# A change to a kernel

A Trainium2 kernel in raw Bass. Each change is traced through the code before it is run; then its result is given, and at the end why.

## The inputs

The reference program's inputs, by name, type and shape:

~~~text
x: float32 [16, 256, 256]
ctx_1024: float32 [16, 256, 256]
mask_BxS2_bk0: bool [16, 256]
mask_1x1xSxS2_ik0: int32 [1, 1, 256, 256]
g_xattn: float32 [4]
g_ffn: float32 [4]
L0_xattn_ln_x_g: float32 [256]
L0_xattn_ln_x_b: float32 [256]
L0_xattn_ln_l_g: float32 [256]
L0_xattn_ln_l_b: float32 [256]
L0_xattn_Wq: float32 [256, 1024]
L0_xattn_Wkv: float32 [256, 2048]
L0_xattn_Wout: float32 [1024, 256]
L0_xattn_ln_o_g: float32 [256]
L0_xattn_ln_o_b: float32 [256]
L0_ffn_Wq: float32 [256, 256]
L0_ffn_bq: float32 [256]
L0_ffn_Wk: float32 [256, 256]
L0_ffn_bk: float32 [256]
L0_ffn_Wv: float32 [256, 256]
L0_ffn_bv: float32 [256]
L0_ffn_Wp: float32 [256, 256]
L0_ffn_bp: float32 [256]
L0_ffn_Wr: float32 [15, 256]
L0_ffn_br: float32 [15]
L0_ffn_Ws: float32 [2, 256]
L0_ffn_bs: float32 [2]
L0_ffn_temperature: float32 [16, 1, 1]
L0_ffn_query_embedding: float32 [16, 1, 16]
L1_xattn_W_out: float32 [256, 256]
L1_xattn_b_out: float32 [256]
L1_ffn_gate_w: float32 [256, 32]
L1_ffn_shared_gate_w: float32 [256, 512]
L1_ffn_shared_up_w: float32 [256, 512]
L1_ffn_shared_down_w: float32 [512, 256]
L1_ffn_routed_gate_w: float32 [32, 256, 512]
L1_ffn_routed_up_w: float32 [32, 256, 512]
L1_ffn_routed_down_w: float32 [32, 512, 256]
L2_xattn_w_sim: float32 [768]
L2_xattn_b_sim: float32 [1]
L2_xattn_W_qv: float32 [1024, 256]
L2_xattn_b_qv: float32 [256]
L2_ffn_Win: float32 [256, 64]
L2_ffn_bin_: float32 [64]
L2_ffn_W1: float32 [64, 16]
L2_ffn_b1: float32 [64, 16]
L2_ffn_W2: float32 [64, 16]
L2_ffn_b2: float32 [64]
L2_ffn_Wout: float32 [64, 256]
L2_ffn_bout: float32 [256]
L3_xattn_w_out: float32 [256, 256]
L3_xattn_b_out: float32 [256]
L3_ffn_router_w: float32 [32, 256]
L3_ffn_router_bias: float32 [32]
L3_ffn_gate_w: float32 [32, 128, 256]
L3_ffn_up_w: float32 [32, 128, 256]
L3_ffn_down_w: float32 [32, 256, 128]
L3_ffn_sgate_w: float32 [512, 256]
L3_ffn_sup_w: float32 [512, 256]
L3_ffn_sdown_w: float32 [256, 512]
~~~

## The kernel

This version passes the check below. Parts that the changes do not touch are left out, as marked.

~~~python
from contextlib import ExitStack
import concourse.bass as bass
from concourse import mybir
P = 128
F32 = mybir.dt.float32
BF16 = mybir.dt.bfloat16
F16 = mybir.dt.float16
I32 = mybir.dt.int32
U32 = mybir.dt.uint32
U8 = mybir.dt.uint8
ALU = mybir.AluOpType
ACT = mybir.ActivationFunctionType
AX = mybir.AxisListType
EPS = 1e-5
FLT_MAX = 3.4028234663852886e38
BIG = 99972459978862329856.0
HEADS = 16
EXPERTS = 32
HD = 16
SLOT = 32
RING = 3
ACCS = 2
# ... lines 23 to 27 left out
    def slot(self, name):
        return self.n[name] % self.slots
    def full(self, name):
        return self.full_sem[self.slot(name)]
    def taken(self, name):
        return self.taken_sem[self.slot(name)]
    def count(self, name):
        return self.n[name] // self.slots + 1
    def wait_room(self, pe, name):
        if self.count(name) > 1:
            pe.wait_ge(self.taken(name), self.count(name) - 1)
    def wait_full(self, eng, name):
        eng.wait_ge(self.full(name), self.count(name))
    def wait_taken(self, eng, name):
        eng.wait_ge(self.taken(name), self.count(name))
class Stage(ExitStack):
    def __init__(self):
        super().__init__()
        self.used = []
def chain(eng, sem, asked=None, given=None):
    def link(ins):
        link.made += 1
        ins.then_inc(sem, 1)
        eng.wait_ge(sem, link.made)
    link.made = 0
    link.asked, link.root_asked, link.root_given = 0, asked, given
    return link
# ... lines 55 to 57 left out
def build(nc, a, out, B, stages):
    T = 2 * B
    D = 256
    C = D // P
    top = ExitStack()
    with top:
        def sb(ctx, name, shape, dt=F32):
            return ctx.enter_context(nc.sbuf_tensor(name, shape, dt))
        def sem(ctx, name):
            made = ctx.enter_context(nc.semaphore(name))
            ctx.used.append(made.num)
            return made
        x_all = sb(top, "x_all", [P, T, D])
        ident = sb(top, "ident", [P, P])
        gates = sb(top, "gates", [P, 8])
        base = sb(top, "base", [P, 32])
        rstd = sb(top, "rstd", [P, 32])
        minus_half = sb(top, "minus_half", [P, 32])
        ring = top.enter_context(nc.psum_tensor("ring", [P, RING, 1024], F32))
        acc = top.enter_context(nc.psum_tensor("acc", [P, ACCS, 512], F32))
        e_iota = sb(top, "e_iota", [P, EXPERTS])
        ones = sb(top, "ones", [P, P], BF16)
        earlier = sb(top, "earlier", [P, P], BF16)
        def rotations(ctx, tag, ring_order, acc_order):
            full = [sem(ctx, f"{tag}_ring_full{i}") for i in range(RING)]
            taken = [sem(ctx, f"{tag}_ring_taken{i}") for i in range(RING)]
            afull = [sem(ctx, f"{tag}_acc_full{i}") for i in range(ACCS)]
            ataken = [sem(ctx, f"{tag}_acc_taken{i}") for i in range(ACCS)]
            return Rotation(ring_order, RING, full, taken), Rotation(acc_order, ACCS, afull, ataken)
# ... lines 87 to 91 left out
        def open_block(ctx):
            if ctx.used:
                ctx.callback(start_over, ctx.used)
            return ctx.enter_context(nc.Block())
# ... lines 96 to 101 left out
                def s_(name, shape, dt=F32):
                    return sb(ctx, f"{tag}_{name}", shape, dt)
# ... lines 104 to 125 left out
                    self.rows = nc.dram_tensor(f"{tag}_rows", (T * P, D), F32, kind="Internal").ap()
                self.turned = nc.dram_tensor(f"{tag}_turned", (P, C, T * P), F32, kind="Internal").ap()
                self.results = nc.dram_tensor(f"{tag}_results", (self.NB * P, D), F32, kind="Internal").ap()
# ... lines 129 to 135 left out
        def route_choose(dve, link, r, b, topped, chosen):
            K = r.K
# ... lines 138 to 158 left out
        def route_count(pe, r, b, bank):
            for t in range(2):
                pe.matmul(bank[:, EXPERTS * t:EXPERTS * t + EXPERTS], earlier[:], r.pairs[:, t, :], start=True, stop=False, skip_group_check=True)
                ins = pe.matmul(bank[:, EXPERTS * t:EXPERTS * t + EXPERTS], ones[:], r.so_far[:, 2 * b + t, :], start=False, stop=True,
                                skip_group_check=True)
            return ins
        def route_count_taken(dve, r, b, bank, bank_taken, count):
            K = r.K
            dve.tensor_tensor(r.work[:], r.chosen[:, :, 2 * b:2 * b + 2, :],
                              bank[:, 0:2 * EXPERTS].rearrange("p (t e) -> p t e", t=2).unsqueeze(1).to_broadcast([P, K, 2, EXPERTS]),
                              ALU.mult).then_inc(bank_taken, 1)
            dve.wait_ge(bank_taken, count)
        def route_rank(dve, link, r, b):
# ... lines 172 to 178 stand in the diff
        ws = shared_w[:].rearrange("p c n -> p (c n)")
        xt = [shared_x[:, g, :].rearrange("p (c n) -> p c n", c=C) for g in range(2)]
        if "A" in stages:
            with ExitStack() as ph:
# ... lines 183 to 185 left out
# ... lines 186 to 192 stand in the diff
# ... lines 193 to 195 left out
                rows = sb(ph, "a_rows", [P, 5, D])
# ... lines 197 to 206 left out
                wide_p = sb(ph, "a_wide_p", [P, 4, 2, 512])
# ... lines 208 to 278 left out
                with Stage() as ctx:
# ... lines 280 to 343 left out
                    def wbank(name):
                        s = wr.slot(name)
                        return ring[:, 2, 512 * s:512 * s + 512] if s < 2 else acc[:, 0, :]
# ... lines 347 to 350 left out
                    def _(sp):
# ... lines 352 to 368 left out
                        for i in range(B + 2):
# ... lines 370 to 381 left out
                            if on(c0):
# ... lines 383 to 385 left out
                                sp.dma_start(rb.rows.rearrange("(b t p) d -> b p t d", t=2, p=P)[c0], heads[:]).then_inc(e_rows_stored, 16)
# ... lines 387 to 394 left out
                            if i == 2:
# ... lines 396 to 402 stand in the diff
                        sp.wait_ge(e_rows_stored, 16 * B)
                        sp.wait_ge(cells_cleared, 16 * cleared)
                    @block.gpsimd
                    def _(pool):
                        def root(k, norm, count):
                            pool.wait_ge(asked[k], count)
                            pool.tensor_tensor(norm[3][:], norm[2][:], minus_half[:, 0:2], ALU.pow).then_inc(given[k], 1)
# ... lines 410 to 996 left out
                    def _(dve):
# ... lines 998 to 1008 left out
                        def norm_give(norm, k, count, src, dst):
                            dve.wait_ge(given[k], count)
                            for t in range(2):
                                ins = dve.tensor_scalar(dst(t), src(t), norm[1][:, t, 0:1], norm[3][:, t:t + 1], ALU.subtract, ALU.mult)
                            return ins
                        def add_bias(b, row):
                            for t in range(2):
                                ins = dve.tensor_tensor(xb(b, t), xb(b, t), row, ALU.add)
                            link(ins)
                        def mask_scores(w, u, t):
                            for j in range(2):
# ... lines 1020 to 1026 stand in the diff
                            dve.reciprocal(w_inv[:, t, 2 * u:2 * u + 2], row_sum[:, t, 2 * u:2 * u + 2]).then_inc(inverted, 1)
# ... lines 1028 to 1307 left out
        def expert_layer(r, HW, gate, w_experts, first, early, finish):
            K, NB, tag = r.K, r.NB, r.tag
            E, G, I = EXPERTS, T // 4, HW // P
            WN = w_experts.shape[2]
            WB, XB, YB = (4 if K == 1 else 8), 4, 8
# ... lines 1313 to 1316 left out
            with ExitStack() as ph:
                def s_(name, shape, dt=F32):
                    return sb(ph, f"{tag}_{name}", shape, dt)
# ... lines 1320 to 1351 left out
                WS = WN - D if finish else WN
# ... lines 1353 to 1369 left out
                with Stage() as ctx:
# ... lines 1371 to 1502 left out
                        def rows(u):
                            pe.wait_ge(loaded[u % XB], 16 * (u // XB + 1))
                            rg.wait_room(pe, ("x", u))
                            for c in range(C):
                                ins = pe.transpose(ring[:, rg.slot(("x", u)), c * P:(c + 1) * P], xg[:, u % XB, c * P:(c + 1) * P], ident[:])
                            ins.then_inc(rg.full(("x", u)), 1)
# ... lines 1509 to 1555 left out
                        def shared_silu(n):
                            name = ("sgu", n // 4, n % 4)
                            rg.wait_full(act, name)
                            if n >= 4 * first + 2:
                                rg.wait_taken(act, ("sgu", (n - 2) // 4, (n - 2) % 4))
                            act.activation(shared_sil[:, n % 2, :], ring[:, rg.slot(name), 0:512], ACT.Silu).then_inc(shared_silued, 1)
                        for n in range(4 * first, 4 * early):
                            shared_silu(n)
                        def put_rows(u):
                            ac.wait_full(act, ("y", u))
                            if u >= XB:
                                act.wait_ge(stored[u % XB], 16 * (u // XB))
                            act.activation(yb[:, u % XB, :], acc[:, ac.slot(("y", u)), 0:D], ACT.Copy).then_inc(ac.taken(("y", u)), 1)
                            ac.wait_taken(act, ("y", u))
                            act.dma_start(r.results.rearrange("(b p) d -> b p d", p=P)[u], yb[:, u % XB, :]).then_inc(stored[u % XB], 16)
# ... lines 1571 to 1584 left out
                    def _(dve):
# ... lines 1586 to 1640 left out
                        def shared_hidden(n):
                            name = ("sgu", n // 4, n % 4)
                            dve.wait_ge(shared_silued, n - 4 * first + 1)
                            if n >= 4 * first + 8 and n % 4 == 0:
                                ac.wait_full(dve, ("dn", 4 * (n // 4 - 2) + 3))
                            dve.tensor_tensor(hidden[:, n // 4 % 2, n % 4, :], shared_sil[:, n % 2, :], ring[:, rg.slot(name), 512:1024], ALU.mult)\
                               .then_inc(rg.taken(name), 1)
                        def shared_add(t):
                            ac.wait_full(dve, ("dn", t))
                            dve.scalar_tensor_tensor(out=x_all[:, t, :], in0=acc[:, ac.slot(("dn", t)), 0:D], scalar=gate, in1=x_all[:, t, :],
                                                     op0=ALU.mult, op1=ALU.add).then_inc(ac.taken(("dn", t)), 1)
# ... lines 1652 to 1684 left out
                        def rows(u):
                            rg.wait_full(dve, ("x", u))
                            if u >= 2:
                                rg.wait_full(dve, ("gu", u - 2))
                            dve.tensor_copy(xgt[:, u % 2, :, :].rearrange("p c n -> p (c n)"), ring[:, rg.slot(("x", u)), 0:D])\
                               .then_inc(rg.taken(("x", u)), 1)
# ... lines 1691 to 1697 left out
                            dve.tensor_tensor(hid[:, u % 2, :], sil[:, u % 2, :], ring[:, rg.slot(("gu", u)), UP:UP + HW], ALU.mult)\
                               .then_inc(rg.taken(("gu", u)), 1)
                        if finish:
# ... lines 1701 to 1704 left out
                            for u in range(early, early + T // 4):
                                for i in range(4):
                                    if u < G:
                                        shared_hidden(4 * u + i)
                                    if early < u <= G:
                                        dve.wait_ge(added, 4 * (4 * (u - early) + i))
                                        shared_add(4 * (u - 1) + i)
                                        ac.wait_taken(dve, ("dn", 4 * (u - 1) + i))
                                    for n in range(4 * (4 * (u - early) + i), 4 * (4 * (u - early) + i) + 4):
                                        result_add(n)
# ... lines 1715 to 1721 stand in the diff
        if "C" in stages:
            with ExitStack() as ph:
                yk = sb(ph, "c_yk", [P, 2, 2, D])
# ... lines 1725 to 1743 left out
                rows = sb(ph, "c_rows", [P, 3, D])
# ... lines 1745 to 1751 left out
# ... lines 1752 to 1758 stand in the diff
# ... lines 1759 to 1768 left out
# ... lines 1769 to 1777 stand in the diff
# ... lines 1778 to 1803 left out
                with Stage() as ctx:
# ... lines 1805 to 1839 left out
                    loaded = sem(ctx, "c_loaded")
                    made = sem(ctx, "c_made")
                    masked = sem(ctx, "c_masked")
                    next_loaded = sem(ctx, "c_next_shared_loaded")
                    s_turned = sem(ctx, "c_s_tanh_ready")
                    block = open_block(ctx)
                    x_loads = [
# ... lines 1847 to 1849 left out
                        (rows[:, 0, :], every("L2_xattn_b_qv")), (rows[:, 1, :], every("L2_ffn_bout")),
# ... lines 1851 to 1857 stand in the diff
                        (w3[:], a["w3_t"].rearrange("(c p) n -> p c n", p=P)),
                        (rd.weights[:], a["route3"].rearrange("(c p) n -> p c n", p=P)),
                        (rd.bias[:], every("L3_ffn_router_bias")),
# ... lines 1861 to 1868 left out
                    def _(sp):
# ... lines 1870 to 1914 left out
                    def _(pool):
                        def root(norm, asked, given, b):
                            pool.wait_ge(asked, b + 1)
                            pool.tensor_tensor(norm[3][:], norm[2][:], minus_half[:, 0:2], ALU.pow).then_inc(given, 1)
                        def gather(b):
                            for t in range(2):
                                pool.indirect_dma_start(out=yk[:, b % 2, t, :], out_offset=None, in_=rb.results,
                                                        in_offset=bass.IndirectOffsetOnAxis(ap=rb.slots[:, 0, 2 * b + t:2 * b + t + 1], axis=0))\
                                    .then_inc(y_gathered[b % 2], 16)
# ... lines 1924 to 1929 stand in the diff
                                for t in range(2):
                                    scatter_rows(pool, b, t, n, x_e[b % 3], e_scattered[b % 3])
# ... lines 1932 to 2433 left out
                    def _(dve):
# ... lines 2435 to 2445 left out
                        def norm_give(norm, given, b, dst):
                            dve.wait_ge(given, b + 1)
                            for t in range(2):
                                ins = dve.tensor_scalar(dst(t), xb(b, t), norm[1][:, t, 0:1], norm[3][:, t:t + 1], ALU.subtract, ALU.mult)
                            return ins
# ... lines 2451 to 2506 left out
                        def n_apply(b):
# ... lines 2508 to 2510 left out
                            norm_give(n_norm, n_given, b, lambda t: q_pad[b % 2][:, t, :, 0:HD]).then_inc(n_queries, 1)
                            dve.wait_ge(n_queries, b + 1)
                        def n_maxima(b, s):
# ... lines 2514 to 2516 left out
# ... lines 2517 to 2523 stand in the diff
# ... lines 2524 to 2530 left out
                        def y_add(b):
                            dve.wait_ge(y_gathered[b % 2], 32 * (b // 2 + 1))
                            for t in range(2):
                                ins = dve.scalar_tensor_tensor(out=xb(b, t), in0=yk[:, b % 2, t, :], scalar=gates[:, 5:6], in1=xb(b, t),
                                                               op0=ALU.mult, op1=ALU.add)
                            link(ins)
# ... lines 2537 to 2547 stand in the diff
                        def e_logits(b):
# ... lines 2549 to 2586 left out
                        def constants():
                            dve.wait_ge(x_loaded, 16 * len(x_loads))
                            for i, g in enumerate((2, 6, 3)):
                                ins = dve.tensor_scalar(rows[:, i, :], rows[:, i, :], gates[:, g:g + 1], None, ALU.mult)
# ... lines 2591 to 2597 stand in the diff
                            gr.wait_taken(dve, ("mask",))
                        for i in range(-4, B + 4):
# ... lines 2600 to 2603 left out
                            if i == -2:
# ... lines 2605 to 2611 stand in the diff
                            if on(done):
# ... lines 2613 to 2617 left out
                            if on(f1):
                                norm_give(f_norm, f_given, f1, lambda t: f_normed[:, t, :]).then_inc(f_ready, 1)
# ... lines 2620 to 2672 left out
                            if on(e1):
                                e_logits(e1)
                                route_choose(dve, link, rd, e1, e_topped, e_chosen)
                                dve.tensor_scalar(rd.sums[:, 0, :], rd.top[:, :, 0], -1.0, None, ALU.mult).then_inc(e_topped, 1)
# ... lines 2677 to 2679 left out
                                add_bias(f1, 1)
# ... lines 2681 to 2688 stand in the diff
    d = {k: v[k] for k in ("x", "ctx_1024", "g_xattn", "g_ffn", "L0_xattn_Wq", "L0_xattn_Wkv", "L0_xattn_Wout",
# ... lines 2690 to 2733 left out
    def turned(w):
        return np.swapaxes(w, -1, -2)
# ... lines 2736 to 2746 left out
    B = arrays["x"].shape[0]
# ... lines 2748 to 2753 left out
~~~

## The check

Each version is built for the chip and then run in the instruction-level simulator with its race detector on. The run must end, and the outputs must be finite and agree with the reference within bounds. A version can fail by a data race, a semaphore race, a deadlock, NaN or inf, wrong values, a read of memory that it has not written, or a refusal by the build. The simulator fills memory that was never written with NaN and refuses most reads of bytes that still belong to an earlier tile.

## Change 1, to the kernel above

~~~diff
--- before.py
+++ after.py
@@ -172,7 +172,7 @@
             link(dve.tensor_reduce(r.rank[:, :, 2 * b:2 * b + 2], r.work[:], AX.X, ALU.add))
         def on(b):
             return 0 <= b < B
-        cells = nc.dram_tensor("d_cells", ((EXPERTS + 1) * T * P, D), F32, kind="Internal").ap()
+        cells = nc.dram_tensor("d_cells", ((EXPERTS + 1) * T * P, D + 8), F32, kind="Internal").ap()
         rb = Routing(top, "b", 1, False)
         shared_w = sb(top, "shared_w", [P, C, 2048])
         shared_x = sb(top, "shared_x", [P, C, 1024])
@@ -186,7 +186,7 @@
                 ln_cols = sb(ph, "a_ln_cols", [P, 4, C])
                 ln_o = sb(ph, "a_ln_o", [P, 2, D])
                 mask_u8 = sb(ph, "a_mask_u8", [P, B, 256], U8)
-                neg_keys = [sb(ph, f"a_neg_keys{i}", [P, 512]) for i in range(2)]
+                neg_keys = [sb(ph, f"a_neg_keys{i}", [P, 512 + 8 * (1 - i)]) for i in range(2)]
                 fq = sb(ph, "a_fq", [P, C, D])
                 fk = sb(ph, "a_fk", [P, C, 4 * P])
                 fv = sb(ph, "a_fv", [P, C, D])
@@ -396,7 +396,7 @@
                                 sp.wait_ge(made, 6)
                             for n in range(5 * (i - 2), min(5 * (i - 1), cleared)) if i >= 2 else ():
                                 sp.dma_start(cells.rearrange("(n p m) d -> n p m d", p=P, m=16)[n],
-                                             neg_keys[0][:, 256:512].unsqueeze(1).to_broadcast([P, 16, D])).then_inc(cells_cleared, 16)
+                                             neg_keys[0][:, 256:520].unsqueeze(1).to_broadcast([P, 16, D + 8])).then_inc(cells_cleared, 16)
                         for g in (TAIL, TAIL + 1):
                             sp.wait_ge(xt_loaded[g % 2], 16 * (g // 2 + 1))
                         sp.wait_ge(e_turned_stored, 16 * B)
@@ -1020,7 +1020,7 @@
                                 name = ("S", w, u, t, j)
                                 h = 2 * u + j
                                 wr.wait_full(dve, name)
-                                dve.tensor_tensor_reduce(wide_p[:, h % 4, t, :], wbank(name), neg_keys[w % 2][:], -0.125, 3.0e38,
+                                dve.tensor_tensor_reduce(wide_p[:, h % 4, t, :], wbank(name), neg_keys[w % 2][:, 0:512], -0.125, 3.0e38,
                                                          ALU.add, ALU.min, row_min[:, h, t:t + 1]).then_inc(wr.taken(name), 1)
                         def invert_sums(w, u, t):
                             dve.wait_ge(weights_ready, 2 * (PAIRS * w + u) + t + 1)
@@ -1715,7 +1715,7 @@
         if "B" in stages:
             expert_layer(rb, 512, gates[:, 5:6], a["experts1"], TAIL, T // 4 - LEAD, False)
         rd = Routing(top, "d", 4, True)
-        last_rows = sb(top, "last_rows", [P, 2, D])
+        last_rows = sb(top, "last_rows", [P, 2, D + 8])
         def scatter_rows(pool, b, t, k, rows, scattered):
             pool.indirect_dma_start(out=cells, out_offset=bass.IndirectOffsetOnAxis(ap=rd.slots[:, k, 2 * b + t:2 * b + t + 1], axis=0),
                                     in_=rows[:, t, :], in_offset=None).then_inc(scattered, 16)
@@ -1752,7 +1752,9 @@
                 h_t = sb(ph, "c_h_t", [P, 8, 256])
                 win = sb(ph, "c_win", [P, C, P])
                 w3 = sb(ph, "c_w3", [P, C, D])
-                mask_i = sb(ph, "c_mask_i", [P, 2, 256], I32)
+                routed = sb(ph, "c_routed", [P, 2, D + 8])
+                mask_i = routed[:].rearrange("p t d -> p (t d)")[:, 0:512].bitcast(I32).rearrange("p (t k) -> p t k", t=2)
+                places_of_tokens = sb(ph, "c_places_of_tokens", [P, 2, 4])
                 neg_mask = sb(ph, "c_neg_mask", [P, 2, 256])
                 neg_mask_t = sb(ph, "c_neg_mask_t", [P, 2, 256], BF16)
                 ident_bf = sb(ph, "c_ident_bf", [P, P], BF16)
@@ -1769,9 +1771,9 @@
                 o_t = sb(ph, "c_o_t", [P, 4, 256])
                 k_t = [sb(ph, f"c_k_t{i}", [P, 4, 256]) for i in range(3)]
                 probs = sb(ph, "c_probs", [P, 4, 2, 2, 256])
-                junk = ws[:, 3072:4096].rearrange("p (s n) -> p s n", s=4)
-                x_e = [last_rows, mask_i[:].bitcast(F32),
-                       rb.chosen[:].rearrange("p k t e -> p (k t e)").bitcast(F32).rearrange("p (t d) -> p t d", t=2)]
+                spare = rb.chosen[:].rearrange("p k t e -> p (k t e)").bitcast(F32)
+                junk = [spare[:, 0:256], spare[:, 256:512], ws[:, 3840:4096], sb(ph, "c_junk", [P, 256])[:]]
+                x_e = [last_rows, routed, ws[:, 3072:3072 + 2 * (D + 8)].rearrange("p (t d) -> p t d", t=2)]
                 hidden = probs[:].rearrange("p s j k n -> p (s j k n)").rearrange("p (s i n) -> p s i n", s=2, i=4)
                 s_tanh = queries_t[:].rearrange("p s g n -> p (s g n)").rearrange("p (s n) -> p s n", s=4)
                 units, first_group = [], T // 4 - LEAD
@@ -1851,7 +1853,7 @@
                         (rows[:, 2, :], every("L3_xattn_b_out")),
                     ]
                     loads = [
-                        (mask_i[:], a["mask_qk"].rearrange("(t p) k -> p t k", p=P)),
+                        (mask_i, a["mask_qk"].rearrange("(t p) k -> p t k", p=P)),
                         (win[:], a["win_twice"].rearrange("(c p) n -> p c n", p=P)),
                         (in_col[:], a["in_col"]), (w1_cols[:], a["w1_cols"]), (b1_cols[:], a["b1_cols"]),
                         (bd2[:], a["bd2"]), (wo2[:], a["wout_twice"]),
@@ -1924,6 +1926,8 @@
                         gather(0)
                         pool.memset(q_pads[:], 0.0).then_inc(made, 1)
                         pool.tensor_copy(ident_bf[:], ident[:]).then_inc(made, 1)
+                        pool.iota(places_of_tokens[:], [[P, 2], [2 * P, 4]], base=P, channel_multiplier=1,
+                                  allow_small_or_imprecise_dtypes=True).then_inc(made, 1)
                         def scatter(b, n):
                             if 0 <= b < B - 1:
                                 pool.wait_ge(e_placed, b + 1)
@@ -2517,7 +2521,7 @@
                             scores = sbank.rearrange("p (j t n) -> p j t n", j=2, t=2)
                             for j in range(2):
                                 for t in range(2):
-                                    ins = dve.tensor_tensor_reduce(junk[:, 2 * j + t, :], scores[:, j, t, :], neg_mask[:, t, :], -1.0, 3.0e38,
+                                    ins = dve.tensor_tensor_reduce(junk[2 * j + t], scores[:, j, t, :], neg_mask[:, t, :], -1.0, 3.0e38,
                                                                    ALU.add, ALU.min, q_pad[b % 2][:, t, 2 * s + j, HD:HD + 1])
                             ins.then_inc(sr.taken(name), 1)
                         def n_heads(b):
@@ -2537,11 +2541,13 @@
                         def e_apply(b):
                             if b >= 3:
                                 dve.wait_ge(e_scattered[b % 3], 16 * 2 * rd.K * (b // 3))
-                            norm_give(rd.norm, e_given, b, lambda t: x_e[b % 3][:, t, :]).then_inc(e_ready, 1)
+                            norm_give(rd.norm, e_given, b, lambda t: x_e[b % 3][:, t, 0:D]).then_inc(e_ready, 1)
                         def e_count_taken(b):
                             fr.wait_full(dve, ("rk", b))
                             route_count_taken(dve, rd, b, fbank, fr.taken(("rk", b)), fr.count(("rk", b)))
                         def e_rank(b):
+                            dve.tensor_copy(x_e[b % 3][:, :, D:D + 4], rd.choice[:].rearrange("p k t -> p t k"))
+                            dve.tensor_scalar(x_e[b % 3][:, :, D + 4:D + 8], places_of_tokens[:], float(8 * P * b), None, ALU.add)
                             route_rank(dve, link, rd, b)
                             dve.scalar_tensor_tensor(out=rd.slots[:, :, 2 * b:2 * b + 2], in0=rd.choice[:], scalar=float(T * P),
                                                      in1=rd.rank[:, :, 2 * b:2 * b + 2], op0=ALU.mult, op1=ALU.add).then_inc(e_placed, 1)
@@ -2591,7 +2597,7 @@
                             link(ins)
                         def mask_in():
                             dve.wait_ge(loaded, 16 * len(loads))
-                            dve.tensor_scalar(neg_mask[:], mask_i[:], 0.0, -BIG, ALU.is_equal, ALU.mult).then_inc(masked, 1)
+                            dve.tensor_scalar(neg_mask[:], mask_i, 0.0, -BIG, ALU.is_equal, ALU.mult).then_inc(masked, 1)
                         def mask_turned():
                             gr.wait_full(dve, ("mask",))
                             dve.tensor_copy(neg_mask_t[:].rearrange("p k n -> p (k n)"), gslot(("mask",))[:, 0:512]).then_inc(gr.taken(("mask",)), 1)
@@ -2605,7 +2611,7 @@
                                 mask_in()
                                 mask_turned()
                             if i == -1:
-                                dve.wait_ge(made, 2)
+                                dve.wait_ge(made, 3)
                             if on(x2):
                                 x_add(x2)
                                 norm_ask(f_norm, f_asked, f1)
@@ -2681,8 +2687,360 @@
                             if on(f2):
                                 add_bias(f2, 2)
                             shared_taken(i, 7)
+        def last_layer(r, gate, w_experts):
+            K, NB, E, G, HW = r.K, r.NB, EXPERTS, T // 4, P
+            WG, XB, YB, EARLY, RES = 2 * C * HW, 8, 8, 2, 8
+            moved = r.chosen[:].rearrange("p k t e -> p (k t e)").bitcast(F32).rearrange("p (s d) -> p s d", s=YB)
+            shared_sil = ws[:, 3072:4096].rearrange("p (s n) -> p s n", s=2)
+            cells_of = cells.rearrange("(n p) d -> n p d", p=P)
+            results = nc.dram_tensor("d_placed_results", (P + K * T * P, D), F32, kind="Internal").ap()
+            with ExitStack() as ph:
+                def s_(name, shape, dt=F32):
+                    return sb(ph, f"d_{name}", shape, dt)
+                hidden = s_("hidden", [P, 2, 4, 512])
+                padded = s_("padded", [P, 3, E])
+                padded_i = s_("padded_i", [P, 2, E], I32)
+                scan_ones = s_("scan_ones", [P, E])
+                starts = s_("starts", [P, 2])
+                passed = s_("passed", [P, 2, E])
+                skipped = s_("skipped", [P, 2, E])
+                blockf = s_("blockf", [P, 2])
+                block_e = s_("block_e", [P, 2])
+                block_cell = s_("block_cell", [P, 3, 2])
+                block_expert = s_("block_expert", [P, 2], I32)
+                block_row = s_("block_row", [P, 2], I32)
+                ones32 = s_("ones32", [P, P])
+                lane = s_("lane", [P, 1])
+                match = s_("match", [P, 2, 4, K])
+                where = s_("where", [P, 4])
+                place = s_("place", [P, NB], U32)
+                we = s_("we", [P, E, WG])
+                wd = s_("wd", [P, E, D])
+                xg = s_("xg", [P, XB, D + 8])
+                xgt = s_("xgt", [P, 2, C, P])
+                sil = s_("sil", [P, 2, HW])
+                hid = s_("hid", [P, 2, HW])
+                hid_t = s_("hid_t", [P, 2, P])
+                shares = s_("gated_shares", [P, K, T])
+                spread = hid
+                expert_of = rb.so_far[:].rearrange("p t e -> p (t e)")[:, 0:4 * P].bitcast(F32)
+                yk = we[:].rearrange("p e n -> p (e n)").rearrange("p (s m d) -> p s m d", s=RES, m=2 * K)
+                ring_order = [("sgu", u, i) for u in range(G) for i in range(4)]
+                bank_order = [("x", 0)]
+                for u in range(NB):
+                    bank_order += [("x", u + 1)] * (u + 1 < NB) + [("gu", u)] + [("ht", u - 1)] * (u >= 1)
+                bank_order += [("ht", NB - 1)]
+                acc_order = [("total",), ("spread",)] + [("dn", t) for t in range(4 * EARLY)] + [("y", u) for u in range(NB)]
+                acc_order += [("dn", t) for t in range(4 * EARLY, T)]
+                with Stage() as ctx:
+                    rg, ac = rotations(ctx, "d", ring_order, acc_order)
+                    lr = Rotation(bank_order, 2 * RING, [sem(ctx, f"d_bank_full{i}") for i in range(2 * RING)],
+                                  [sem(ctx, f"d_bank_taken{i}") for i in range(2 * RING)])
+                    def bank(name):
+                        s = lr.slot(name)
+                        return ring[:, s // 2, 512 * (s % 2):512 * (s % 2) + 512]
+                    xt_loaded = [sem(ctx, f"d_xt_loaded{u}") for u in range(2)]
+                    consts = sem(ctx, "d_consts")
+                    linked = sem(ctx, "d_linked")
+                    experts_ready = sem(ctx, "d_experts_ready")
+                    spread_made = sem(ctx, "d_block_experts_spread")
+                    weights_loaded = sem(ctx, "d_weights_loaded")
+                    scattered = sem(ctx, "d_last_rows_scattered")
+                    shared_silued = sem(ctx, "d_shared_silued")
+                    loaded = [sem(ctx, f"d_rows_loaded{i}") for i in range(XB)]
+                    stored = [sem(ctx, f"d_rows_stored{i}") for i in range(YB)]
+                    placed = sem(ctx, "d_places_found")
+                    silued = sem(ctx, "d_silued")
+                    fetched = [sem(ctx, f"d_results_fetched{i}") for i in range(RES)]
+                    gated = sem(ctx, "d_shares_gated")
+                    added = sem(ctx, "d_added")
+                    out_stored = sem(ctx, "d_out_stored")
+                    block = open_block(ctx)
+                    @block.sync
+                    def _(sp):
+                        for n in range(4):
+                            e = slice(8 * n, 8 * n + 8)
+                            sp.dma_start(we[:, e, :], w_experts[e, :, 0:WG].rearrange("e p n -> p e n")).then_inc(weights_loaded, 16)
+                        sp.dma_start(wd[:], w_experts[:, :, WG:WG + D].rearrange("e p n -> p e n")).then_inc(weights_loaded, 16)
+                        def rows(u):
+                            row = sp.value_load(block_row[u % P:u % P + 1, u // P:u // P + 1], min_val=0, max_val=(E + 1) * T - 1)
+                            if u >= XB:
+                                lr.wait_full(sp, ("x", u - XB))
+                                sp.wait_ge(placed, (u - XB) // 4 + 1)
+                            sp.dma_start(xg[:, u % XB, :], cells_of[bass.ds(row, 1), :, :].rearrange("o p d -> (o p) d")).then_inc(loaded[u % XB], 16)
+                        def shared_tokens(u):
+                            rg.wait_full(sp, ("sgu", u - 2, 3))
+                            sp.dma_start(xt[u % 2], r.turned[:, :, 512 * u:512 * u + 512]).then_inc(xt_loaded[u % 2], 16)
+                        def fetch(b):
+                            if b >= RES:
+                                sp.wait_ge(added, 2 * K * (b - RES + 1))
+                            sp.dma_start(yk[:, b % RES, :, :], results[P:P + K * T * P, :].rearrange("(b m p) d -> b p m d", m=2 * K, p=P)[b])\
+                              .then_inc(fetched[b % RES], 16)
+                        sp.wait_ge(experts_ready, 1)
+                        sp.wait_ge(scattered, 16 * 2 * K)
+                        for u in range(XB):
+                            rows(u)
+                        for u in range(2, 4):
+                            shared_tokens(u)
+                        for u in range(XB, NB):
+                            rows(u)
+                        for i in range(YB):
+                            sp.wait_ge(stored[i], 16 * ((NB - 1 - i) // YB + 1))
+                        for b in range(RES):
+                            fetch(b)
+                        for b in range(B):
+                            if b % 3 == 0 and 4 + b // 3 < G:
+                                shared_tokens(4 + b // 3)
+                            if b + RES < B:
+                                fetch(b + RES)
+                            sp.wait_ge(added, 2 * K * (b + 1))
+                            ac.wait_taken(sp, ("dn", 2 * b))
+                            ac.wait_taken(sp, ("dn", 2 * b + 1))
+                            sp.dma_start(out.rearrange("b (t p) d -> b p t d", p=P)[b], x_all[:, 2 * b:2 * b + 2, :]).then_inc(out_stored, 16)
+                        sp.wait_ge(out_stored, 16 * B)
+                    @block.gpsimd
+                    def _(pool):
+                        pool.iota(starts[:], [[P * P, 2]], base=0, channel_multiplier=P, allow_small_or_imprecise_dtypes=True).then_inc(consts, 1)
+                        pool.memset(scan_ones[:], 1.0).then_inc(consts, 1)
+                        pool.memset(ones32[:], 1.0).then_inc(consts, 1)
+                        pool.iota(lane[:], [[0, 1]], base=0, channel_multiplier=1, allow_small_or_imprecise_dtypes=True).then_inc(consts, 1)
+                        for k in range(K):
+                            for t in range(2):
+                                scatter_rows(pool, B - 1, t, k, last_rows, scattered)
+                        for u in range(NB):
+                            pool.wait_ge(placed, u // 4 + 1)
+                            ac.wait_taken(pool, ("y", u))
+                            pool.indirect_dma_start(out=results, out_offset=bass.IndirectOffsetOnAxis(ap=place[:, u:u + 1], axis=0),
+                                                    in_=moved[:, u % YB, :], in_offset=None).then_inc(stored[u % YB], 16)
+                    @block.tensor
+                    def _(pe):
+                        name = ("total",)
+                        pe.matmul(acc[:, ac.slot(name), 0:E], ones[:], r.so_far[:, T, :], start=True, stop=True).then_inc(ac.full(name), 1)
+                        def shared_in(u, i):
+                            name = ("sgu", u, i)
+                            rg.wait_room(pe, name)
+                            for j in range(2):
+                                for c in range(C):
+                                    ins = pe.matmul(ring[:, rg.slot(name), 512 * j:512 * j + 512],
+                                                    ws[:, 1024 * j + 512 * c + P * i:1024 * j + 512 * c + P * i + P],
+                                                    xt[u % 2][:, c, :], start=(c == 0), stop=(c == C - 1))
+                            ins.then_inc(rg.full(name), 1)
+                        def shared_out(t):
+                            u, name = t // 4, ("dn", t)
+                            ac.wait_room(pe, name)
+                            if t % 4 == 0:
+                                for i in range(4):
+                                    rg.wait_taken(pe, ("sgu", u, i))
+                            for i in range(4):
+                                ins = pe.matmul(acc[:, ac.slot(name), 0:D], hidden[:, u % 2, i, (t % 4) * P:(t % 4 + 1) * P],
+                                                ws[:, 2048 + D * i:2048 + D * i + D], start=(i == 0), stop=(i == 3))
+                            ins.then_inc(ac.full(name), 1)
+                        def spread_experts():
+                            name = ("spread",)
+                            pe.wait_ge(consts, 4)
+                            pe.wait_ge(spread_made, 1)
+                            for c in range(2):
+                                ins = pe.matmul(acc[:, ac.slot(name), P * c:P * c + P], ones32[:], spread[:, c, :], start=True, stop=True,
+                                                skip_group_check=True)
+                            ins.then_inc(ac.full(name), 1)
+                        def rows(u):
+                            pe.wait_ge(loaded[u % XB], 16 * (u // XB + 1))
+                            lr.wait_room(pe, ("x", u))
+                            for c in range(C):
+                                ins = pe.transpose(bank(("x", u))[:, c * P:(c + 1) * P], xg[:, u % XB, c * P:(c + 1) * P], ident[:])
+                            ins.then_inc(lr.full(("x", u)), 1)
+                        def gate_up(u, e):
+                            lr.wait_taken(pe, ("x", u))
+                            lr.wait_room(pe, ("gu", u))
+                            w = we[:, bass.ds(e, 1), :].rearrange("p o (j c n) -> p (o j) c n", j=2, c=C)
+                            for c in range(C):
+                                ins = pe.matmul(bank(("gu", u))[:, 0:2 * HW], xgt[:, u % 2, c, :], w[:, :, c, :], start=(c == 0), stop=(c == C - 1))
+                            ins.then_inc(lr.full(("gu", u)), 1)
+                        def turn(u):
+                            lr.wait_taken(pe, ("gu", u))
+                            lr.wait_room(pe, ("ht", u))
+                            pe.transpose(bank(("ht", u))[:, 0:P], hid[:, u % 2, :], ident[:]).then_inc(lr.full(("ht", u)), 1)
+                        def down(u, e):
+                            lr.wait_taken(pe, ("ht", u))
+                            ac.wait_room(pe, ("y", u))
+                            pe.matmul(acc[:, ac.slot(("y", u)), 0:D], hid_t[:, u % 2, :], wd[:, bass.ds(e, 1), :].rearrange("p o n -> p (o n)"),
+                                      start=True, stop=True).then_inc(ac.full(("y", u)), 1)
+                        for i in range(2):
+                            shared_in(0, i)
+                        spread_experts()
+                        for i in range(2, 4):
+                            shared_in(0, i)
+                        for i in range(4):
+                            shared_in(1, i)
+                            shared_out(i)
+                        for i in range(4):
+                            shared_out(4 + i)
+                        pe.wait_ge(experts_ready, 1)
+                        pe.wait_ge(weights_loaded, 16 * 5)
+                        rows(0)
+                        experts = []
+                        for u in range(NB):
+                            experts.append(pe.value_load(block_expert[u % P:u % P + 1, u // P:u // P + 1], min_val=0, max_val=E - 1))
+                            if u + 1 < NB:
+                                rows(u + 1)
+                            gate_up(u, experts[u])
+                            if u >= 2:
+                                down(u - 2, experts[u - 2])
+                            if u >= 1:
+                                turn(u - 1)
+                        down(NB - 2, experts[NB - 2])
+                        turn(NB - 1)
+                        down(NB - 1, experts[NB - 1])
+                        for name in bank_order[-2 * RING:]:
+                            lr.wait_taken(pe, name)
+                        for u in range(EARLY, G):
+                            pe.wait_ge(xt_loaded[u % 2], 16 * (u // 2))
+                            for i in range(4):
+                                shared_in(u, i)
+                                if u > EARLY:
+                                    shared_out(4 * (u - 1) + i)
+                        for i in range(4):
+                            shared_out(4 * (G - 1) + i)
+                    @block.scalar
+                    def _(act):
+                        def shared_silu(n):
+                            name = ("sgu", n // 4, n % 4)
+                            rg.wait_full(act, name)
+                            if n >= 2:
+                                rg.wait_taken(act, ("sgu", (n - 2) // 4, (n - 2) % 4))
+                            act.activation(shared_sil[:, n % 2, :], ring[:, rg.slot(name), 0:512], ACT.Silu).then_inc(shared_silued, 1)
+                        def put_rows(u):
+                            ac.wait_full(act, ("y", u))
+                            if u >= YB:
+                                act.wait_ge(stored[u % YB], 16 * (u // YB))
+                            act.activation(moved[:, u % YB, :], acc[:, ac.slot(("y", u)), 0:D], ACT.Copy).then_inc(ac.taken(("y", u)), 1)
+                        for n in range(4 * EARLY):
+                            shared_silu(n)
+                        def turned(u):
+                            lr.wait_full(act, ("ht", u))
+                            act.activation(hid_t[:, u % 2, :], bank(("ht", u))[:, 0:P], ACT.Copy).then_inc(lr.taken(("ht", u)), 1)
+                        for u in range(NB):
+                            lr.wait_full(act, ("gu", u))
+                            if u >= 2:
+                                lr.wait_taken(act, ("gu", u - 2))
+                            act.activation(sil[:, u % 2, :], bank(("gu", u))[:, 0:HW], ACT.Silu).then_inc(silued, 1)
+                            if u >= 2:
+                                put_rows(u - 2)
+                            if u >= 1:
+                                turned(u - 1)
+                        put_rows(NB - 2)
+                        turned(NB - 1)
+                        put_rows(NB - 1)
+                        for n in range(4 * EARLY, 4 * G):
+                            shared_silu(n)
+                    @block.vector
+                    def _(dve):
+                        link = chain(dve, linked)
+                        def starts_of_experts():
+                            name = ("total",)
+                            ac.wait_full(dve, name)
+                            dve.wait_ge(consts, 4)
+                            dve.tensor_scalar(padded[:, 0, :], acc[:, ac.slot(name), 0:E], float(P - 1), None, ALU.add).then_inc(ac.taken(name), 1)
+                            ac.wait_taken(dve, name)
+                            link(dve.tensor_copy(padded_i[:, 0, :], padded[:, 0, :]))
+                            link(dve.tensor_scalar(padded_i[:, 1, :], padded_i[:, 0, :], -P, None, ALU.bitwise_and))
+                            link(dve.tensor_copy(padded[:, 0, :], padded_i[:, 1, :]))
+                            link(dve.tensor_tensor_scan(padded[:, 1, :], scan_ones[:], padded[:, 0, :], 0.0, ALU.mult, ALU.add))
+                        def experts_of_blocks():
+                            link(dve.tensor_tensor(passed[:], padded[:, 1, :].unsqueeze(1).to_broadcast([P, 2, E]),
+                                                   starts[:].unsqueeze(2).to_broadcast([P, 2, E]), ALU.is_le))
+                            link(dve.tensor_tensor(skipped[:], passed[:], padded[:, 0, :].unsqueeze(1).to_broadcast([P, 2, E]), ALU.mult))
+                            dve.tensor_reduce(block_cell[:, 0, :], skipped[:], AX.X, ALU.add)
+                            link(dve.tensor_reduce(blockf[:], passed[:], AX.X, ALU.add))
+                            link(dve.scalar_tensor_tensor(out=block_cell[:, 1, :], in0=blockf[:], scalar=float(T * P), in1=starts[:],
+                                                          op0=ALU.mult, op1=ALU.add))
+                            dve.tensor_scalar(block_e[:], blockf[:], float(E - 1), None, ALU.min)
+                            link(dve.tensor_tensor(block_cell[:, 2, :], block_cell[:, 1, :], block_cell[:, 0, :], ALU.subtract))
+                            dve.tensor_copy(block_expert[:], block_e[:])
+                            dve.tensor_scalar(block_row[:], block_cell[:, 2, :], 1.0 / P, None, ALU.mult).then_inc(experts_ready, 1)
+                            for c in range(2):
+                                ins = dve.tensor_scalar(spread[:, c, :], ident[:], block_e[:, c:c + 1], None, ALU.mult)
+                            ins.then_inc(spread_made, 1)
+                        def take_experts():
+                            name = ("spread",)
+                            ac.wait_full(dve, name)
+                            dve.tensor_copy(expert_of[:], acc[:, ac.slot(name), 0:2 * P]).then_inc(ac.taken(name), 1)
+                        def find_places(u):
+                            n, s = min(4, NB - u), u % XB
+                            for i in range(n):
+                                dve.wait_ge(loaded[s + i], 16 * (u // XB + 1))
+                            link(dve.tensor_tensor(match[:, 0, 0:n, :], xg[:, s:s + n, D:D + K],
+                                                   expert_of[:, u:u + n].unsqueeze(2).to_broadcast([P, n, K]), ALU.is_equal))
+                            link(dve.tensor_tensor(match[:, 1, 0:n, :], match[:, 0, 0:n, :], xg[:, s:s + n, D + K:D + 2 * K], ALU.mult))
+                            link(dve.tensor_reduce(where[:, 0:n], match[:, 1, 0:n, :], AX.X, ALU.add))
+                            dve.tensor_scalar(place[:, u:u + n], where[:, 0:n], lane[:, 0:1], None, ALU.max).then_inc(placed, 1)
+                        def shared_hidden(n):
+                            name = ("sgu", n // 4, n % 4)
+                            dve.wait_ge(shared_silued, n + 1)
+                            if n >= 8 and n % 4 == 0:
+                                ac.wait_full(dve, ("dn", 4 * (n // 4 - 2) + 3))
+                            dve.tensor_tensor(hidden[:, n // 4 % 2, n % 4, :], shared_sil[:, n % 2, :], ring[:, rg.slot(name), 512:1024], ALU.mult)\
+                               .then_inc(rg.taken(name), 1)
+                        def shared_add(t):
+                            ac.wait_full(dve, ("dn", t))
+                            dve.scalar_tensor_tensor(out=x_all[:, t, :], in0=acc[:, ac.slot(("dn", t)), 0:D], scalar=gate, in1=x_all[:, t, :],
+                                                     op0=ALU.mult, op1=ALU.add).then_inc(ac.taken(("dn", t)), 1)
+                        def add_results(b):
+                            dve.wait_ge(fetched[b % RES], 16 * (b // RES + 1))
+                            for k in range(K):
+                                for t in range(2):
+                                    n = 2 * (K * b + k) + t
+                                    if k:
+                                        dve.wait_ge(added, n - 1)
+                                    dve.scalar_tensor_tensor(out=x_all[:, 2 * b + t, :], in0=yk[:, b % RES, 2 * k + t, :],
+                                                             scalar=shares[:, k, 2 * b + t:2 * b + t + 1], in1=x_all[:, 2 * b + t, :],
+                                                             op0=ALU.mult, op1=ALU.add).then_inc(added, 1)
+                        def rows(u):
+                            lr.wait_full(dve, ("x", u))
+                            if u >= 2:
+                                lr.wait_full(dve, ("gu", u - 2))
+                            dve.tensor_copy(xgt[:, u % 2, :, :].rearrange("p c n -> p (c n)"), bank(("x", u))[:, 0:D])\
+                               .then_inc(lr.taken(("x", u)), 1)
+                        starts_of_experts()
+                        experts_of_blocks()
+                        take_experts()
+                        dve.tensor_scalar(shares[:], r.shares[:], gate, None, ALU.mult).then_inc(gated, 1)
+                        for n in range(4):
+                            shared_hidden(n)
+                        for n in range(4):
+                            shared_hidden(4 + n)
+                            shared_add(n)
+                        for n in range(4):
+                            shared_add(4 + n)
+                        find_places(0)
+                        rows(0)
+                        for u in range(NB):
+                            if u + 1 < NB:
+                                rows(u + 1)
+                            dve.wait_ge(silued, u + 1)
+                            if u >= 2:
+                                lr.wait_full(dve, ("ht", u - 2))
+                            dve.tensor_tensor(hid[:, u % 2, :], sil[:, u % 2, :], bank(("gu", u))[:, HW:2 * HW], ALU.mult)\
+                               .then_inc(lr.taken(("gu", u)), 1)
+                            if u % 4 == 1 and u + 3 < NB:
+                                find_places(u + 3)
+                        dve.wait_ge(gated, 1)
+                        for t in range(4 * EARLY):
+                            ac.wait_taken(dve, ("dn", t))
+                        steps = 4 * (G - EARLY)
+                        for n in range(steps + 4):
+                            if n < steps:
+                                shared_hidden(4 * EARLY + n)
+                            if n >= 4:
+                                t = 4 * EARLY + n - 4
+                                if n > 2:
+                                    dve.wait_ge(added, 2 * K * min(n - 2, B))
+                                shared_add(t)
+                                ac.wait_taken(dve, ("dn", t))
+                            if 2 <= n < B + 2:
+                                add_results(n - 2)
         if "D" in stages:
-            expert_layer(rd, 128, gates[:, 7:8], a["experts3"], 0, 1, True)
+            last_layer(rd, gates[:, 7:8], a["experts3"])
 def lay_out(v):
     import numpy as np
     v = {k: np.asarray(x) for k, x in v.items()}
~~~

### Trace

1. Hunks in order:
   - `cells` rows widen from D to D + 8.
   - `neg_keys[0]` becomes 520 wide, and the clearing DMA reads 256:520. The phase A reduce reads 0:512.
   - `last_rows` is [P,2,264]. `mask_i` becomes a view of the new `routed`, and `places_of_tokens` is new.
   - `junk` moves to `rb.chosen`, ws 3840:4096 and a new tile. `x_e[2]` moves to ws 3072:3600.
   - Pool adds an iota with a third `made`, and DVE waits 3.
   - `e_rank` adds two writes of columns D:D+8.
   - `last_layer` replaces `expert_layer` for D: resident weights, new rotations `rg`, `ac`, `lr`, placed scatters into `results`, and contiguous fetches.

2. Clearing. `(n p m) d` with m=16 gives [P,16,264], and the source broadcast has the same shape. Who writes `neg_keys[0][:, 512:520]`? The writers are in left-out lines behind `made, 6`. A whole-tile memset covers them; a 0:512 write would not. This stays open.

3. Aliases in C, taking T=32 (B=16) as trial size. `rb.chosen` holds 1·32·32 bf16 = 512 fp32, so the two junk slices fit. `x_e[2]` ends at 3072+528=3600, below 3840. `mask_i` takes 512 of the 528 words of `routed`. DVE reads it in `mask_in` at i = -2, and before `e_apply(1)` it waits in `mask_turned` for the mask bank, which PE fills after waiting for `masked`. `e_apply(b)` waits for 128·(b//3) on its slot before reuse, and the new columns follow it. The end-of-stage wait for the scatter of b=14 is left out; reading `cells` in D needs that same completion.

4. `e_rank` reads `rd.choice` before the links of `route_rank`. Is the write of choice ordered? `route_count_taken` ends with `dve.wait_ge(bank_taken, count)` on a DVE instruction later than `route_choose`, if the left-out loop calls it first, as the bank use suggests. Both new writes precede the `e_placed` increment, and `scatter` waits `pool.wait_ge(e_placed, b + 1)`. The iota is covered by `made` 3.

5. Place values: iota gives P + p + P·t + 2P·k, plus 8·P·b. Row = P + P(8b+2k+t) + p. The fetch `"(b m p) d -> b p m d"` with m=8 reads m = 2k+t, as `yk[:, b % RES, 2 * k + t, :]` expects. The largest is below 17,000, exact in fp32. A padding cell holds zeros: for expert 0 all four choices match, but the place is 0, so `max` with `lane` gives row p of the first P rows.

6. Block experts. Column 128c+j of the ones32 product is `block_e[j,c]`, and `starts` is 128·(p+128c), so they agree. `spread` is `hid`, first rewritten after DVE waits for the spread bank. `expert_of` needs 512 of the so_far bf16 elements; `so_far[:, T, :]` on the other Routing suggests 33·32=1056. Its read in `find_places` follows silued waits that pass through DVE's own `shared_hidden(0)`, so it is ordered.

7. Bank rotation: x0=0, x1=1, gu0=2, x2=3, gu1=4, ht0=5, x3=6, gu2=7, ht1=8. PE issues rows(0), rows(1), gate_up(0), rows(2), gate_up(1), turn(0), the same order. x3 waits for x0, gu2 for x1, ht1 for gu0, all taken earlier by DVE. In the middle, x(u+1) waits x(u-1), gu(u) waits gu(u-2), and ht(u-1) waits ht(u-3), which ACT takes at its trip u-2. The early `sgu` banks are drained by `rg.wait_taken` in `shared_out(4)`. Coming back, `bank_order[-2 * RING:]` covers all six slots.

8. Could `xg` stall? `find_places(4)` runs at u=1, `find_places(8)` at u=5. Rows 8..11 need placed ≥ 1 and x0..x3 full, both met. Row 12 needs placed ≥ 2, given at u=1. Pool block 4 needs placed 2, also met. An `xg` slot is rewritten only after its transpose (`lr.wait_full`) and its place read. `hid_t` is guarded by ACT's own wait for y(u-2), `moved` by `stored[u % YB]`, and `xgt` by gu(u-2) full.

9. `yk` overlays `we`: 8·8·256 = 16384 = 32·512. SP waits every `stored[i]` for its final count; each follows y taken, so PE is past all weight reads. `results` rows P onwards are all written by then. Spare cell blocks reach at most 32·32+31 = 1055 if NB is K·T+E, inside 33·32.

10. Tail. At n, `shared_add(n+4)` waits added 8·min(n-2, B), exactly the increments of the `add_results` calls before it. `add_results` then starts after `ac.wait_taken`. Within it, the previous write of the same tile is index n-2, and the wait is n-1. n=27 gives t=31. SP at b=9 waits sgu(5,3), reachable with DVE at n=12, which needs fetch(10) issued at b=2. At n=17 fetch(15) comes from b=7, whose own waits need dn15, n=11. No cycle. xt counts for u=2,4 are 16 and 32.

11. Group 1: `shared_in(1, i)` reads `xt[1]` with no D wait, while the old D call had early=1. Whether C loads both groups is in left-out lines. Likewise the `(j c n)` order of `experts3` and the [P,2,128] moving operand against a 256-wide output cannot be checked.

12. Scatter targets: padding rows of successive blocks hit the same rows 0..127 of `results`, with up to eight scatters in flight. The Trainium skill's DMA page says nothing orders DMAs across engines, and duplicates within one DMA leave one writer. Within one DMA, rows are unique, since `lane` differs per partition. Across DMAs it is a real write-write overlap, on rows the fetch `results[P:...]` never reads. Values are unharmed. Whether the detector resolves runtime indices is not shown; the existing unordered scatters into whole `cells` show it does not charge the whole tensor.

13. Space in D: we 64 KiB, wd 32, hidden 16, xg 8.25, small tiles about 12, plus x_all 32 and shared tiles 24. About 188 KiB before the Routing tiles and constants; a complete total cannot be formed. C grows by a little over 1 KiB.

14. Weighing: the printed counts, slots and aliases close. The riskiest new access is the `yk` fetch over `we`, closed by `sp.wait_ge(stored[i], 16 * ((NB - 1 - i) // YB + 1))`. The remaining doubts are the overlapping discard rows (a race), then the unseen writer of columns 512:520 and the load of `xt[1]`. The forecast leans to a pass.

Verdict before the run: it passes the check (chance of passing: 66 in 100).

### Result

The version failed with a data race.

~~~text
RaceCondition: Single-core race (core 0)
WRITE(d_placed_results) without proper synchronization with prior op WRITE(d_placed_results) that updates d_rows_stored3 to 16, but this WRITE only waited on d_rows_stored3 >= 0 since its last clear or decrement (16 increments before that are not counted). Both are SDMA packets (numbered per (queue, engine) ring, over the whole run, in the order their producers registered them): prior is packet #226 on SWDGE queue 0 (qPoolDynamic) engine 8; current is packet #229 on SWDGE queue 0 (qPoolDynamic) engine 8: same ring (engine 8), but no packet from #226 up to (not including) #229 carries DMB or WB [cut]
Prior Instruction I-43164 :  PL DMACopy out=[dt.float32@d_placed_results_set:[[256, 16512], [1, 256]]] in=[dt.float32@d_chosen_set+768:[[2048, 128], [1, 256]], dt.uint32@d_place_set+3:[[159, 128], [1, 1]], R[Pool_last_index_43162]] queue=qPoolDynamic mode=Copy oob_is_err=True cce_op=AluOpType.bypass single_packet=False ant_dge_precooked=False  update:S[d_rows_stored3]+=16
Current Instruction I-43179 :  PL DMACopy out=[dt.float32@d_placed_results_set:[[256, 16512], [1, 256]]] in=[dt.float32@d_chosen_set+1536:[[2048, 128], [1, 256]], dt.uint32@d_place_set+6:[[159, 128], [1, 1]], R[Pool_last_index_43177]] queue=qPoolDynamic mode=Copy oob_is_err=True cce_op=AluOpType.bypass single_packet=False ant_dge_precooked=False  update:S[d_rows_stored6]+=16
~~~

## Trying a fix

Step 12 found this overlap: `d_rows_stored3` and `d_rows_stored6` belong to the scatters of blocks 3 and 6, whose padding rows share the discard rows 0..127. The message is cut after WB. Each of the `YB` scatters in flight needs its own P discard rows.

~~~diff
--- before.py
+++ after.py
@@ -1927,5 +1927,5 @@
                         pool.memset(q_pads[:], 0.0).then_inc(made, 1)
                         pool.tensor_copy(ident_bf[:], ident[:]).then_inc(made, 1)
-                        pool.iota(places_of_tokens[:], [[P, 2], [2 * P, 4]], base=P, channel_multiplier=1,
+                        pool.iota(places_of_tokens[:], [[P, 2], [2 * P, 4]], base=8 * P, channel_multiplier=1,
                                   allow_small_or_imprecise_dtypes=True).then_inc(made, 1)
                         def scatter(b, n):
@@ -2694,5 +2694,5 @@
             shared_sil = ws[:, 3072:4096].rearrange("p (s n) -> p s n", s=2)
             cells_of = cells.rearrange("(n p) d -> n p d", p=P)
-            results = nc.dram_tensor("d_placed_results", (P + K * T * P, D), F32, kind="Internal").ap()
+            results = nc.dram_tensor("d_placed_results", (YB * P + K * T * P, D), F32, kind="Internal").ap()
             with ExitStack() as ph:
                 def s_(name, shape, dt=F32):
@@ -2711,5 +2711,5 @@
                 block_row = s_("block_row", [P, 2], I32)
                 ones32 = s_("ones32", [P, P])
-                lane = s_("lane", [P, 1])
+                lane = s_("lane", [P, YB])
                 match = s_("match", [P, 2, 4, K])
                 where = s_("where", [P, 4])
@@ -2775,5 +2775,5 @@
                             if b >= RES:
                                 sp.wait_ge(added, 2 * K * (b - RES + 1))
-                            sp.dma_start(yk[:, b % RES, :, :], results[P:P + K * T * P, :].rearrange("(b m p) d -> b p m d", m=2 * K, p=P)[b])\
+                            sp.dma_start(yk[:, b % RES, :, :], results[YB * P:YB * P + K * T * P, :].rearrange("(b m p) d -> b p m d", m=2 * K, p=P)[b])\
                               .then_inc(fetched[b % RES], 16)
                         sp.wait_ge(experts_ready, 1)
@@ -2804,5 +2804,5 @@
                         pool.memset(scan_ones[:], 1.0).then_inc(consts, 1)
                         pool.memset(ones32[:], 1.0).then_inc(consts, 1)
-                        pool.iota(lane[:], [[0, 1]], base=0, channel_multiplier=1, allow_small_or_imprecise_dtypes=True).then_inc(consts, 1)
+                        pool.iota(lane[:], [[P, YB]], base=0, channel_multiplier=1, allow_small_or_imprecise_dtypes=True).then_inc(consts, 1)
                         for k in range(K):
                             for t in range(2):
@@ -2974,5 +2974,5 @@
                             link(dve.tensor_tensor(match[:, 1, 0:n, :], match[:, 0, 0:n, :], xg[:, s:s + n, D + K:D + 2 * K], ALU.mult))
                             link(dve.tensor_reduce(where[:, 0:n], match[:, 1, 0:n, :], AX.X, ALU.add))
-                            dve.tensor_scalar(place[:, u:u + n], where[:, 0:n], lane[:, 0:1], None, ALU.max).then_inc(placed, 1)
+                            dve.tensor_tensor(place[:, u:u + n], where[:, 0:n], lane[:, s:s + n], ALU.max).then_inc(placed, 1)
                         def shared_hidden(n):
                             name = ("sgu", n // 4, n % 4)
~~~

Block u discards into rows P·(u % 8) + p. Block u + 8 reuses them only after ACT waited for `stored[u % YB]` and Pool for that block's taken count. Real places start at 8·P, above the largest discard row 1023, and the fetch starts there too. `lane` grows by 28 bytes per partition. What remains is a hidden second fault, such as the unseen load of `xt[1]` or the writer of columns 512:520. Chance of passing: 80 in 100.

The patched version passed the check.

The run confirms that the patch cures the fault for the check; the patched version was not run on a chip. The eight blocks that can be in flight discard into different rows, and block u + 8 follows the wait for `stored[u % YB]`. It gives up no overlap, only 896 more rows of `results`. Discard rows for every block, `NB * P` of them, should also do; the discard rows would then not rest on the slot wait, but the reuse of `moved` still would. The passing run showed no fault in `xt[1]` or columns 512:520; the lines that load and write them are left out.

## Why change 1 failed

The deciding rule is the one in the message: two writes of the same DRAM row need an order between them, and one ring gives none. The Trainium skill's page "DMA: Bandwidth & Descriptors" agrees that the same engine and queue do not order two DMAs. Before the change `put_rows` stored block u into its own rows of `r.results`, so no two blocks shared a row. A chip would likely be unharmed (not run): `results[P:P + K * T * P, :]` never reads rows 0..127, and real rows are unique.

The trace in hindsight. Step 12 found the overlap, then let unread values soften the finding. The check fails on two unordered writes to the same memory, whether or not anything reads it. Its other argument points the opposite way: if unordered scatters into `cells` pass because their rows differ, the detector tells rows apart, and these rows coincide. Step 14 then ranked the overlap as a doubt, although no wait in the Pool loop closes it: `pool.wait_ge(placed, u // 4 + 1)` and `ac.wait_taken(pool, ("y", u))` leave the scatters of the last seven blocks open.

Step 9 bounded the spare blocks on the condition that NB is K·T + E, which is 160 with T = 32. The message's `[159, 128]` gives NB = 159, which harms none of its bounds. The doubts left in steps 2 and 11 concern lines that the repair leaves alone, and the patched version passed. The space asked about in step 13 sufficed, since the failing version was itself built and run.

To carry over. When a scatter sends unused rows to a shared discard area, compare the rows of every pair of scatters that can be in flight together; a row nobody reads still counts as a write-write race in this check unless the writes are ordered, for example by a completion wait.
